# A change to a kernel

A Trainium2 kernel in raw Bass. Each change is traced through the code before it is run; then its result is given, and at the end why.

## The inputs

From the reference program:

~~~python
kernel_name = 'mk_cond_resid_d4_seqx_r4_8ca259'
~~~

The reference program's inputs, by name, type and shape:

~~~text
x: float32 [64, 64, 512]
itok_B_0_3: int32 [64]
itok_B_0_6: int32 [64]
itok_B_0_7: int32 [64]
itok_B_1_198: int32 [64]
L0_cond_W_base: float32 [512, 512]
L0_cond_Wt: float32 [512, 512]
L0_cond_A: float32 [4, 16, 512]
L0_cond_B_w: float32 [4, 512, 16]
L0_cond_Wp: float32 [512, 512]
L0_cond_scaling: float32 [4]
L1_cond_W: float32 [512, 512]
L1_cond_A: float32 [8, 16, 512]
L1_cond_Bm: float32 [8, 512, 16]
L1_cond_scalings: float32 [8]
L2_cond_weights: float32 [8, 64, 64]
L3_cond_weights: float32 [200, 64, 64]
~~~

## The kernel

This version passes the check below. Parts that the changes do not touch are left out, as marked.

~~~python
from contextlib import ExitStack
import concourse.bass as bass
from concourse import mybir
ALU = mybir.AluOpType
ACT = mybir.ActivationFunctionType
F32 = mybir.dt.float32
F32R = mybir.dt.float32r
I32 = mybir.dt.int32
PART = 128
BATCH = 64
SEQ = 64
D = 512
RANK = 16
E0 = 4
E1 = 8
E2 = 8
E3 = 200
KC = D // PART
PAIRS = BATCH * SEQ // PART
QUAD = 4
QUADS = PAIRS // QUAD
W3_FIRST = 12
W3_TURN = 4
CROSSED = 2
R0 = E0 * RANK
R1 = E1 * RANK
EF = E0 * E1
ZR = 4 * RANK
W2J = E2 * SEQ // PART
def wait(eng, sem, value):
    if not isinstance(value, int) or value > 0:
        eng.wait_ge(sem, value)
def build(nc, x, e0_ids, e1_ids, e2_ids, e3_ids, w_base, w_t, a0, b0, w_p, s0, w1, a1, b1, s1, w2, w3, out):
    ctx = ExitStack()
    with ctx:
        def sb(name, shape, dt=F32, of=ctx):
            return of.enter_context(nc.sbuf_tensor(name, shape, dt))
        def sem(name):
            return ctx.enter_context(nc.semaphore(name))
        v_table = nc.dram_tensor("v_table", [EF * RANK + R1, D], F32, kind="Internal").ap()
# ... lines 41 to 47 left out
        one = sb("one", [1, PART])
# ... lines 49 to 64 left out
        g01 = sb("g01", [PART, 2, KC, D], F32R)
        second = ExitStack()
        wb_sb = sb("wb_sb", [PART, KC, D], of=second)
        wt_sb = sb("wt_sb", [PART, KC, D], of=second)
        second.close()
        u_sel = [sb(f"u_sel{n}", [PART, KC, 2, ZR // 2]) for n in range(QUAD)]
# ... lines 71 to 73 left out
        third = ExitStack()
        wpT = sb("wpT", [PART, KC, D], of=third)
        third.close()
        yy = [sb(f"yy{u}", [PART, KC, 2, PART], F32R) for u in range(QUAD)]
        wb = sb("wb", [PART, 2, KC, D], F32R)
        g1 = sb("g1", [PART, 2, KC, D], F32R)
# ... lines 80 to 94 left out
        cross_sum = sb("cross_sum", [PART, R0])
        cross = sb("cross", [PART, 2, R0])
        v0g1_low = sb("v0g1_low", [R0, D])
        v0g1 = sb("v0g1", [PART, D])
# ... lines 99 to 109 left out
        y_ps = ctx.enter_context(nc.psum_tensor("y_ps", [PART, QUAD, D], F32))
        o_ps = [ctx.enter_context(nc.psum_tensor(f"o_ps{n}", [PART, D], F32)) for n in range(QUAD)]
        bank = [y_ps[:, 0, :], y_ps[:, 1, :], y_ps[:, 2, :], o_ps[2][:, :],
                o_ps[0][:, :], o_ps[1][:, :], y_ps[:, 3, :], o_ps[3][:, :]]
        ones_set = sem("ones_set")
        ident_set = sem("ident_set")
# ... lines 116 to 124 left out
        w3_in = [sem(f"w3_in{n}") for n in range(3)]
        w3_more = sem("w3_more")
        w1_plus, wb_plus = sem("w1_plus"), sem("wb_plus")
        b_scaled = sem("b_scaled")
        w3_plus = sem("w3_plus")
        setup_ps = sem("setup_ps")
        setup_act = sem("setup_act")
        setup_dve = sem("setup_dve")
        table_out = sem("table_out")
        iota_set, code_step, code_set, rows_set = sem("iota_set"), sem("code_step"), sem("code_set"), sem("rows_set")
        v_rows_set = sem("v_rows_set")
        w2_placed = sem("w2_placed")
        p_done, p_set = sem("p_done"), sem("p_set")
        x_in = [sem(f"x_in{h}") for h in range(2)]
        y_done, yh_set, yl_set = sem("y_done"), sem("yh_set"), sem("yl_set")
        yf_set = sem("yf_set")
        u_placed = sem("u_placed")
        z_done, z_set = sem("z_done"), sem("z_set")
        v_in = sem("v_in")
        v_done = sem("v_done")
        o_done, o_set, o_set_dve = sem("o_done"), sem("o_set"), sem("o_set_dve")
        o_out = [sem(f"o_out{h}") for h in range(2)]
        x_rows = x.rearrange("(n b) s d -> n (b s) d", b=2).rearrange("n p d -> p n d")
        out_rows = out.rearrange("(n b) s d -> n (b s) d", b=2).rearrange("n p d -> p n d")
        w3_flat = w3.rearrange("e c d -> (e c) d")
        ORDER = {"g1_0": 0, "g1_0d": 2, "g1_1": 1, "g1_2": 2, "g1_3": 6, "wpT_0": 0, "wpT_1": 1, "wpT_2": 2, "wpT_3": 6,
                 "a1T": 0, "a0T": 2, "w2T": 1, "vu": 6, "vuT": 0, "gu1T": 2, "v1": 1, "cross": 6,
                 "gu1": 2, "v0g1": 6,
                 "g01_0": 4, "g01_1": 5, "v_0": 1, "v_1": 2, "v_2": 0, "v_3": 6, "g01_2": 3, "g01_3": 7}
        ACT_STEPS = ["g1_0", "g1_0d", "g1_1", "wb_high_1", "g1_2", "g1_3", "wpT_0", "wb_high_2", "wpT_2", "a1T", "wb_high_3",
                     "vu", "v0T", "gu1T", "v1", "vuT", "gu1", "v0g1", "v0g1_both",
                     "g01_0", "g01_1", "g01_2", "g01_3"]
        DVE_STEPS = ["wb_high_0", "wb_high_0d", "wb_low_0", "g1_0", "g1_0d", "g1_1", "wb_low_1", "g1_2", "g1_3",
                     "wpT_1", "wb_low_2", "wpT_3", "a0T", "a1T", "w2T_0", "w2T", "wb_low_3",
                     "vuT", "cross_lows", "cross", "cross_even", "cross_odd", "v0g1",
                     "v_2", "v_1", "v_3", "v_0",
                     "g01_0", "g01_1", "g01_2", "g01_3"]
        ACT_DONE = {name: n + 1 for n, name in enumerate(ACT_STEPS)}
        DVE_DONE = {name: n + 1 for n, name in enumerate(DVE_STEPS)}
        place = {name: n for n, name in enumerate(ORDER)}
        def y_of(u):
            at = D // 2 * (u % 2)
            return y_ps[:, u // 2 * 2:u // 2 * 2 + 2, at:at + D // 2].rearrange("p b (k t) -> p b k t", k=KC)
        p_bank = y_ps[:, 1, 0:QUAD * SEQ]
        def crossed(i):
            return not isinstance(i, int) or i >= CROSSED
        def token_rows(i, u, b):
            at = SEQ * ((b + u) % 2 if crossed(i) else b)
            return slice(at, at + SEQ)
        last_halves = (o_ps[QUAD - 1][:, 0:D // 2], y_ps[:, 2, 0:D // 2])
        def y_count(i, u):
            return u + 1 if isinstance(i, int) and i == 0 else QUAD * i + (u + 2) % QUAD + 1
        def z_rows(u, b):
            at = SEQ // 2 * (2 * (u % 2) + (b + u // 2) % 2)
            return slice(at, at + SEQ // 2)
        def bank_of(name):
            return bank[ORDER[name]]
        block = ctx.enter_context(nc.Block())
        @block.sync
        def _(sp):
            w1_rows = w1.rearrange("(c p) (k d) -> p k c d", p=PART, d=PART)
            wb_rows = w_base.rearrange("(c p) d -> p c d", p=PART)
            wp_rows = w_p.rearrange("(c p) d -> p c d", p=PART)
            def load_wb(k):
                sp.dma_start(wb_sb[:, k, :], wb_rows[:, k, :]).then_inc(wb_in[k], 16)
            for k in range(KC):
                sp.dma_start(w1_sb[:, k, :, :], w1_rows[:, k, :, :]).then_inc(w1_in[k], 16)
                if k < 2:
                    load_wb(k)
            for h in range(2):
                sp.dma_start(wp_sb[:, 2 * h:2 * h + 2, :], wp_rows[:, 2 * h:2 * h + 2, :]).then_inc(wp_in[h], 16)
            load_wb(2)
            sp.dma_start(a1_sb[:, :], a1.rearrange("f r d -> (f r) d")).then_inc(a1_in, 16)
            sp.dma_start(a0_sb[:, :], a0.rearrange("e r d -> (e r) d")).then_inc(a0_in, 16)
# ... lines 199 to 205 left out
            def load(i, h):
                if isinstance(i, int) and i < 2:
                    wait(sp, y_done, 2 * i * (h + 1))
                else:
                    wait(sp, y_done, QUAD * (i - 1) + QUAD - 2 * h)
                sp.dma_start(x_raw[:, 2 * h:2 * h + 2, :],
                             x_rows[:, bass.ds(QUAD * i + 2 * h, 2), :]).then_inc(x_in[h], 16)
            def store_last(u):
                if u % 2 == 1 and u < QUAD - 1:
                    sp.wait_ge(o_set_dve, 2 * (QUADS - 1) + 1)
                else:
                    sp.wait_ge(o_set, 2 * (QUADS - 1) + (u + 1) // 2 + 1)
                sp.dma_start(out_rows[:, PAIRS - QUAD + u, :], o_sb[:, u, :]).then_inc(o_out[u // 2], 16)
            def store(i, h):
                sp.wait_ge(o_set, 2 * i + h + 1)
                sp.wait_ge(o_set_dve, 2 * i + h + 1)
                sp.dma_start(out_rows[:, bass.ds(QUAD * i + 2 * h, 2), :],
                             o_sb[:, 2 * h:2 * h + 2, :]).then_inc(o_out[h], 16)
# ... lines 224 to 235 left out
            store(0, 0)
            def turn(i, more=True):
                store(i - 1, 1)
                if more:
                    for h in (1, 0):
                        load(i + 2, h)
                store(i, 0)
            with sp.Fori(1, QUADS - 2) as i:
                turn(i)
            turn(QUADS - 2, more=False)
            store(QUADS - 2, 1)
            for u in range(QUAD - 1):
                store_last(u)
            for half in range(2):
                if half == 0:
                    sp.wait_ge(o_set_dve, 2 * QUADS)
                else:
                    sp.wait_ge(o_set, 2 * QUADS + 1)
                to = slice(D // 2 * half, D // 2 * half + D // 2)
                sp.dma_start(out_rows[:, PAIRS - 1, to], o_sb[:, QUAD - 1, to]).then_inc(o_out[1], 16)
            for h in range(2):
                sp.wait_ge(o_out[h], 16 * (QUADS - 1) + 32 + 16 * h)
        @block.gpsimd
        def _(pool):
# ... lines 260 to 270 left out
            def gather_w3(pairs):
                for j in pairs:
                    pool.indirect_dma_start(
                        out=w3_all[:, j, :], out_offset=None, in_=w3_flat,
                        in_offset=bass.IndirectOffsetOnAxis(ap=w3_rows[:, j:j + 1], axis=0)
                    ).then_inc(w3_in[min(j // QUAD, 2)] if j < W3_FIRST else w3_more, 16)
            def fetch_v(i):
                wait(pool, v_done, 2 * QUAD * i)
                for h in range(2):
                    pool.indirect_dma_start(
                        out=v_sel[:, h, :], out_offset=None, in_=v_table,
                        in_offset=bass.IndirectOffsetOnAxis(ap=v_rows[:, h, i:i + 1], axis=0)
                    ).then_inc(v_in, 16)
            def place_u(i, h):
                code = pool.value_load(ef_code2[0:1, bass.ds(QUAD // 2 * i + h, 1)], min_val=0, max_val=(E0 * E1) ** 4 - 1)
                for u in range(2):
                    for b in range(2):
                        at = 5 * (2 * u + b)
                        for part, e in ((0, (code >> at) & (E0 - 1)), (1, ((code >> (at + 2)) & (E1 - 1)) + E0)):
                            nc.gpsimd.tensor_copy(
                                u_sel[2 * h + u][:, :, b, RANK * part:RANK * part + RANK],
                                u_tab[:, :, bass.ds(e, 1), :].rearrange("p k a r -> p k (a r)")
                            ).then_inc(u_placed, 1)
            def plus_wb(k):
                pool.wait_ge(wb_in[k], 16)
                blk = wb_sb[:, k, PART * k:PART * k + PART]
                nc.gpsimd.tensor_tensor(blk, blk, ident[:, :], ALU.add).then_inc(wb_plus, 1)
# ... lines 298 to 314 left out
            def gather_turn(i):
                first = W3_FIRST + W3_TURN * i
                if first < PAIRS:
                    wait(pool, w3_more, 16 * W3_TURN * i)
                    gather_w3(range(first, first + W3_TURN))
            pool.wait_ge(z_done, 1)
# ... lines 321 to 337 left out
        def _(act):
            for n, t in enumerate((e0_ids, e1_ids, e2_ids, e3_ids)):
                act.dma_start(ids_row[:, n, :], t.partition_broadcast(1)).then_inc(ids_in, 16)
            def read(name, dst, src):
                act.wait_ge(setup_ps, place[name] + 1)
                nc.scalar.activation(dst, src, ACT.Copy).then_inc(setup_act, 1)
            def high(dst, src):
                nc.scalar.activation(dst, src, ACT.Copy).then_inc(setup_act, 1)
            def high_wb(k):
                act.wait_ge(wb_plus, k + 1)
                high(wb[:, 0, k, :], wb_sb[:, k, :])
            def read_g1(k):
                read(f"g1_{k}", g1[:, 0, k, :], bank_of(f"g1_{k}"))
            read("g1_0", g1[:, 0, 0, PART:], bank_of("g1_0")[:, PART:])
            read("g1_0d", g1[:, 0, 0, 0:PART], bank_of("g1_0d")[:, 0:PART])
            read_g1(1)
            high_wb(1)
            for k in range(2, KC):
                read_g1(k)
            read("wpT_0", wpT[:, 0, :], bank_of("wpT_0"))
            high_wb(2)
            read("wpT_2", wpT[:, 2, :], bank_of("wpT_2"))
            read("a1T", a1T[:, 0, :, :].rearrange("p k r -> p (k r)"), bank_of("a1T"))
            high_wb(3)
            read("vu", vu[:, :], bank_of("vu"))
            vuT = bank_of("vuT").rearrange("p (k m r) -> p k m r", k=KC, m=2)
            read("vuT", v0T[:, :, 0, :], vuT[:, :, 0, :])
            read("gu1T", gu1T[:, :], bank_of("gu1T"))
            read("v1", v1[:, :].rearrange("p (n s) -> p s n", s=KC),
                 bank_of("v1").rearrange("p (s n) -> p s n", s=KC))
            act.wait_ge(setup_dve, DVE_DONE["vuT"])
            read("vuT", u_tab[:, :, 0:E0, :].rearrange("p k e r -> p k (e r)"), vuT[:, :, 1, :])
            read("gu1", u_tab[:, :, E0:, :].rearrange("p k f r -> p k (f r)"),
                 bank_of("gu1").rearrange("p (k r) -> p k r", k=KC))
            def high_y(i, u):
                act.wait_ge(yf_set, y_count(i, u))
                wait(act, o_done, QUAD * (i - 1) + u + 1)
                nc.scalar.activation(yy[u][:, :, 0, :], y_all[u][:, :, :], ACT.Copy).then_inc(yh_set, 1)
            def copy_p(i):
                act.wait_ge(p_done, 2 * QUAD * (i + 1))
                wait(act, y_done, QUAD * i)
                if crossed(i):
                    nc.scalar.activation(p_now[:, :, :].rearrange("p (v w) d -> p w v d", w=2),
                                         y_ps[:, 1:3, 0:2 * SEQ].rearrange("p w (v d) -> p w v d", d=SEQ),
                                         ACT.Copy).then_inc(p_set, 1)
                else:
                    nc.scalar.activation(p_now[:, :, :], p_bank.rearrange("p (n d) -> p n d", d=SEQ),
                                         ACT.Copy).then_inc(p_set, 1)
            def copy_half_z(h):
                act.wait_ge(z_done, h + 1)
                nc.scalar.activation(z[:, h, :], y_ps[:, 0, SEQ * h:SEQ * h + SEQ], ACT.Copy).then_inc(z_set, 1)
            def copy_z(i, bank):
                act.wait_ge(z_done, i + 2)
                act.wait_ge(v_done, 2 * QUAD * i)
                nc.scalar.activation(z[:, :, :], bank[:, 0:2 * SEQ].rearrange("p (h t) -> p h t", h=2),
                                     ACT.Copy).then_inc(z_set, 1)
            def copy_out(i, u, by=None):
                if by is None:
                    act.wait_ge(o_done, QUAD * i + u + 1)
                else:
                    act.wait_ge(v_done, by)
                wait(act, o_out[u // 2], 16 * i)
                nc.scalar.activation(o_sb[:, u, :], o_ps[u][:, :], ACT.Copy).then_inc(o_set, 1)
            def turn(i, more=True):
                if more:
                    copy_p(i + 1)
                high_y(i, 3)
                copy_z(i, o_ps[0] if more else y_ps[:, 0, :])
                if more:
                    high_y(i + 1, 0)
                    copy_out(i, 0)
                    high_y(i + 1, 1)
                    copy_out(i, 2)
                    high_y(i + 1, 2)
            copy_p(0)
            read("v0g1", v0g1_low[:, :], bank_of("v0g1")[R0:, :])
            act.wait_ge(setup_dve, DVE_DONE["v0g1"])
            high(v0g1[R0:, :], v0g1[0:R0, :])
            def read_g01(k):
                read(f"g01_{k}", g01[:, 0, k, :], bank_of(f"g01_{k}"))
            high_y(0, 0)
            for k in range(2):
                read_g01(k)
            high_y(0, 1)
            for k in range(2, KC):
                read_g01(k)
            copy_half_z(0)
            copy_p(1)
            for u in range(2, QUAD):
                high_y(0, u)
            copy_half_z(1)
            for u in range(3):
                high_y(1, u)
            for u in (0, 2):
                copy_out(0, u, by=2 * QUAD)
            turn(1)
            with act.Fori(2, QUADS - 1) as i:
                turn(i)
            turn(QUADS - 1, more=False)
            copy_out(QUADS - 1, 0, by=2 * QUAD * QUADS)
            copy_out(QUADS - 1, 2)
            act.wait_ge(o_done, PAIRS + 1)
            act.wait_ge(o_out[1], 16 * (QUADS - 1))
            nc.scalar.activation(o_sb[:, QUAD - 1, D // 2:], last_halves[1], ACT.Copy).then_inc(o_set, 1)
        @block.vector
        def _(dve):
            def link(ins):
                steps[0] += 1
                ins.then_inc(code_step, 1)
                dve.wait_ge(code_step, steps[0])
            steps = [0]
            def find_w3_rows():
                dve.wait_ge(iota_set, 1)
                for b in range(2):
                    half = slice(SEQ * b, SEQ * b + SEQ)
                    plain = QUAD * CROSSED
                    link(nc.vector.tensor_scalar(lane64[half, :], lane[half, :], float(-SEQ * b), None, ALU.add))
                    link(nc.vector.scalar_tensor_tensor(
                        out=w3_rows[half, 0:plain], in0=ids[half, 3, 0:2 * plain].rearrange("p (j b) -> p b j", b=2)[:, b],
                        scalar=float(SEQ), in1=lane64[half, 0:plain], op0=ALU.mult, op1=ALU.add))
                    step = 3 - 2 * b
                    last = nc.vector.scalar_tensor_tensor(
                        out=w3_rows[half, plain:].rearrange("p (i c) -> p c i", c=2),
                        in0=ids[half, 3, 2 * plain:].rearrange("p (i c) -> p c i", c=4)[:, b:b + step + 1:step],
                        scalar=float(SEQ), in1=lane64[half, plain:].rearrange("p (i c) -> p c i", c=2),
                        op0=ALU.mult, op1=ALU.add)
                    if b == 0:
                        link(last)
                last.then_inc(rows_set, 1)
            def find_row_shift():
                dve.wait_ge(iota_set, 1)
                even = owner[:, :].rearrange("p (j two) -> p two j", two=2)[:, 0]
                link(nc.vector.tensor_tensor(is_e2[:, :], even[:, 0:2], even[:, 2:4], ALU.add))
                link(nc.vector.tensor_tensor(is_e[:, :], is_e2[:, 0:1], is_e2[:, 1:2], ALU.add))
                for g in range(4):
                    rows = slice(2 * RANK * g, 2 * RANK * g + 2 * RANK)
                    link(nc.vector.scalar_tensor_tensor(
                        out=row_shift[rows, :], in0=is_e[rows, :], scalar=float(RANK - EF * RANK), in1=lane[rows, 0:1],
                        op0=ALU.mult, op1=ALU.add))
                    link(nc.vector.tensor_scalar(row_shift[rows, :], row_shift[rows, :],
                                                 float(EF * RANK - RANK - 2 * RANK * g), None, ALU.add))
            def find_v_rows():
                dve.wait_ge(ids_set, 1)
# ... lines 481 to 485 left out
                for g in range(4):
                    rows = slice(2 * RANK * g, 2 * RANK * g + 2 * RANK)
                    step = 5 - 2 * (g % 2)
                    pick = ef_ids[rows, 2, :].rearrange("p (i c) -> p c i", i=QUADS)[:, g:g + step + 1:step]
# ... lines 490 to 493 left out
            def scale(n, b_in, b_sb, b_by, s_sb):
                dve.wait_ge(b_in, 32)
                nc.vector.tensor_tensor(b_by[:, :, :, :].rearrange("p s e r -> p e s r"), b_sb[:, :, :, :],
                                        s_sb[:, :].unsqueeze(2).unsqueeze(3).to_broadcast([PART, n, KC, RANK]),
                                        ALU.mult).then_inc(b_scaled, 1)
            def read(name, dst, src, in1, op):
                dve.wait_ge(setup_ps, place[name] + 1)
                nc.vector.tensor_tensor(dst, src, in1, op).then_inc(setup_dve, 1)
            def low(dst, src, high, ready):
                dve.wait_ge(setup_act, ACT_DONE[ready])
                nc.vector.tensor_tensor(dst, src, high.bitcast(F32), ALU.subtract).then_inc(setup_dve, 1)
            def read_low(name, dst, src, high):
                dve.wait_ge(setup_act, ACT_DONE[name])
                read(name, dst, src, high.bitcast(F32), ALU.subtract)
            def low_wb(k):
                if k == 0:
                    dve.wait_ge(setup_dve, DVE_DONE["wb_high_0d"])
                    nc.vector.tensor_tensor(wb[:, 1, 0, :], wb_sb[:, 0, :], wb[:, 0, 0, :].bitcast(F32),
                                            ALU.subtract).then_inc(setup_dve, 1)
                else:
                    low(wb[:, 1, k, :], wb_sb[:, k, :], wb[:, 0, k, :], f"wb_high_{k}")
            def low_g1(k):
                read_low(f"g1_{k}", g1[:, 1, k, :], bank_of(f"g1_{k}"), g1[:, 0, k, :])
# ... lines 517 to 519 left out
            for b in range(2):
                half = slice(SEQ * b, SEQ * b + SEQ)
                nc.vector.tensor_copy(ident2[half, :], ident[half, half]).then_inc(ident2_set, 1)
            find_row_shift()
            dve.wait_ge(wb_in[0], 16)
# ... lines 525 to 548 left out
            for to in (code_part[:, 1, 0:BATCH // 2], code_part[:, 2, 0:BATCH // 4], g_code[:, :]):
                two = src.rearrange("p (j b) -> p b j", b=2)
                last = nc.vector.scalar_tensor_tensor(out=to, in0=two[:, 1], scalar=step_of, in1=two[:, 0],
                                                      op0=ALU.mult, op1=ALU.add)
                src, step_of = to, step_of * step_of
# ... lines 554 to 557 left out
            def copy(name, dst, src):
                dve.wait_ge(setup_ps, place[name] + 1)
                nc.vector.tensor_copy(dst, src).then_inc(setup_dve, 1)
            copy("wpT_1", wpT[:, 1, :], bank_of("wpT_1"))
            low_wb(2)
            copy("wpT_3", wpT[:, 3, :], bank_of("wpT_3"))
            scale(E0, b0_in, b0_sb, b0_now, s0_sb)
            copy("a0T", a0T[:, :, :].rearrange("p k r -> p (k r)"), bank_of("a0T")[:, 0:KC * R0])
            read_low("a1T", a1T[:, 1, :, :].rearrange("p k r -> p (k r)"), bank_of("a1T"),
                     a1T[:, 0, :, :].rearrange("p k r -> p (k r)"))
            w2_bank = bank_of("w2T")[0:SEQ, :].rearrange("p (j g a) -> p g a j", j=W2J, g=E2)
            eye = ident[0:SEQ, 0:SEQ].rearrange("p (a j) -> p a j", j=W2J).unsqueeze(1).to_broadcast([SEQ, E2, SEQ // W2J, W2J])
            for b in range(2):
                read("w2T", w2T[SEQ * b:SEQ * b + SEQ, :, :].rearrange("p g (a j) -> p g a j", j=W2J), w2_bank, eye, ALU.add)
            low_wb(3)
            def copy_y(i, u):
                dve.wait_ge(y_done, QUAD * i + (QUAD if (u >= 2) == (isinstance(i, int) and i == 0) else 2))
                wait(dve, z_done, u // 2 + 1 if isinstance(i, int) and i == 1 else i + 1 if not isinstance(i, int) or i > 1 else 0)
                wait(dve, yl_set, QUAD * (i - 1) + u + 1)
                nc.vector.tensor_copy(y_all[u][:, :, :].rearrange("p k (b t) -> p b k t", b=2),
                                      y_of(u)).then_inc(yf_set, 1)
            def low_y(i, u):
                dve.wait_ge(yh_set, QUAD * i + u + 1)
                wait(dve, o_done, QUAD * (i - 1) + u + 1)
                nc.vector.tensor_tensor(yy[u][:, :, 1, :], y_all[u][:, :, :],
                                        yy[u][:, :, 0, :].bitcast(F32), ALU.subtract).then_inc(yl_set, 1)
            def add_w3(i, to=w3_now):
                if isinstance(i, int) and i < 3:
                    dve.wait_ge(w3_in[i], 16 * QUAD if i < 2 else 16 * (W3_FIRST - 2 * QUAD))
                else:
                    dve.wait_ge(w3_more, 16 * W3_TURN * (i - 2))
                if to is w3_now:
                    wait(dve, p_done, 2 * QUAD * i)
                nc.vector.tensor_tensor(to[:, :, :], w3_all[:, bass.ds(QUAD * i, QUAD), :], ident2[:, :].unsqueeze(1).to_broadcast([PART, QUAD, SEQ]),
                                        ALU.add).then_inc(w3_plus, 1)
            def load_g(i):
                return dve.value_load(g_code[0:1, bass.ds(i, 1)], min_val=0, max_val=E2 ** (2 * QUAD) - 1)
            def place_w2(i, to=w2_sel, code=None, pairs=range(QUAD)):
                if to is w2_sel:
                    wait(dve, p_done, 2 * QUAD * i)
                if code is None:
                    code = load_g(i)
                for u in pairs:
                    for b in range(2):
                        g = (code >> (3 * (2 * u + b))) & (E2 - 1)
                        rows = token_rows(i, u, b)
                        nc.vector.tensor_copy(to[rows, u, :],
                                              w2T[rows, bass.ds(g, 1), :].rearrange("p a c -> p (a c)")
                                              ).then_inc(w2_placed, 1)
            def copy_out(i, u, by=None):
                if by is None:
                    dve.wait_ge(o_done, QUAD * i + u + 1)
                else:
                    dve.wait_ge(v_done, by)
                wait(dve, o_out[u // 2], 16 * i)
                nc.vector.tensor_copy(o_sb[:, u, :], o_ps[u][:, :]).then_inc(o_set_dve, 1)
            def turn(i, ahead=True, more=True):
                copy_out(i - 1, 3)
                low_y(i, 3)
                if more:
                    for u in (2, 3, 0, 1):
                        copy_y(i + 1, u)
                if ahead:
                    place_w2(i + 2)
                    add_w3(i + 2)
                if more:
                    low_y(i + 1, 0)
                    copy_out(i, 1)
                    low_y(i + 1, 1)
                    low_y(i + 1, 2)
            dve.wait_ge(setup_dve, DVE_DONE["w2T"])
            dve.wait_ge(code_set, 1)
            scale(E1, b1_in, b1_sb, b1_by, s1_sb)
            place_w2(0)
            next_code = load_g(1)
            place_w2(1, w2_next, next_code, range(0, 2))
            dve.wait_ge(setup_act, ACT_DONE["v0T"])
            vuT = bank_of("vuT").rearrange("p (k m r) -> p k m r", k=KC, m=2)
            read("vuT", v0T[:, :, 1, :], vuT[:, :, 0, :], v0T[:, :, 0, :].bitcast(F32), ALU.subtract)
            dve.wait_ge(ident2_set, 2)
            add_w3(0)
            place_w2(1, w2_next, next_code, range(2, QUAD))
            copy("cross", cross_sum[:, :], bank_of("cross")[:, R0:2 * R0])
            dve.wait_ge(setup_dve, DVE_DONE["cross_lows"])
            read("cross", cross_sum[:, :], bank_of("cross")[:, 0:R0], cross_sum[:, :], ALU.add)
            dve.wait_ge(setup_dve, DVE_DONE["cross"])
            nc.vector.tensor_tensor(cross[:, 0, :], cross_sum[:, :], is_e[:, :].to_broadcast([PART, R0]),
                                    ALU.mult).then_inc(setup_dve, 1)
            dve.wait_ge(setup_dve, DVE_DONE["cross_even"])
            nc.vector.tensor_tensor(cross[:, 1, :], cross_sum[:, :], cross[:, 0, :],
                                    ALU.subtract).then_inc(setup_dve, 1)
            add_w3(1, w3_next)
# ... lines 650 to 652 left out
            for u in range(2):
                copy_y(0, u)
            low_y(0, 0)
            dve.wait_ge(setup_act, ACT_DONE["v0g1_both"])
            for g in (2, 1, 3, 0):
                read(f"v_{g}", v_tab[:, g, :], bank_of(f"v_{g}"), v0g1[:, :], ALU.add)
            def low_g01(t):
                read_low(f"g01_{t}", g01[:, 1, t, :], bank_of(f"g01_{t}"), g01[:, 0, t, :])
            for k in range(KC):
                low_g01(k)
            low_y(0, 1)
            for u in range(2, QUAD):
                copy_y(0, u)
            for u in range(2, QUAD):
                low_y(0, u)
            place_w2(2)
            for u in (2, 3, 0, 1):
                copy_y(1, u)
            add_w3(2)
            for u in range(3):
                low_y(1, u)
            copy_out(0, 1, by=2 * QUAD)
            turn(1)
            with dve.Fori(2, QUADS - 2) as i:
                turn(i)
            turn(QUADS - 2, ahead=False)
            turn(QUADS - 1, ahead=False, more=False)
            copy_out(QUADS - 1, 1)
            dve.wait_ge(o_done, PAIRS)
            dve.wait_ge(o_out[1], 16 * (QUADS - 1))
            nc.vector.tensor_copy(o_sb[:, QUAD - 1, 0:D // 2], last_halves[0]).then_inc(o_set_dve, 1)
        @block.tensor
        def _(pe):
            def free_bank(name):
                last = None
                for before in list(ORDER)[:place[name]]:
                    if ORDER[before] == ORDER[name]:
                        last = before
                if last in ACT_DONE:
                    pe.wait_ge(setup_act, ACT_DONE[last])
                if last in DVE_DONE:
                    pe.wait_ge(setup_dve, DVE_DONE[last])
            def mm(dst, lhsT, rhs, start, stop):
                return nc.tensor.matmul(dst, lhsT, rhs, start=start, stop=stop)
            def gu1T_part(chunks):
                for k in chunks:
                    for a, b in ((0, 0), (0, 1), (1, 0)):
                        last = mm(bank_of("gu1T"), a1T[:, a, k, :], wb[:, b, k, :],
                                  k == 0 and a == b == 0, k == KC - 1 and a == 1)
                return last
            def flip(name, src, chunks, rows=PART):
                for k in range(chunks):
                    last = nc.tensor.transpose(bank_of(name)[:, rows * k:rows * k + rows],
                                               src[:, PART * k:PART * k + PART], ident[0:rows, 0:rows])
                last.then_inc(setup_ps, 1)
            def g01_part(k, t, parts):
                for a, b in parts:
                    last = mm(bank_of(f"g01_{t}"), wb[:, a, k, PART * t:PART * t + PART], g1[:, b, k, :],
                              k == 0 and a == b == 0, k == KC - 1 and a == 1)
                return last
            def g01_high():
                pe.wait_ge(setup_act, ACT_DONE["g1_0d"])
                pe.wait_ge(setup_dve, DVE_DONE["wb_high_0"])
                for t in (1, 2, 3, 0):
                    if t == 0:
                        pe.wait_ge(setup_dve, DVE_DONE["wb_high_0d"])
                    g01_part(0, t, ((0, 0),))
            def g01_step(k, blocks=range(KC)):
                pe.wait_ge(setup_dve, max(DVE_DONE["g1_0d" if k == 0 else f"g1_{k}"], DVE_DONE[f"wb_low_{k}"]))
                for t in blocks:
                    last = g01_part(k, t, ((0, 1), (1, 0)) if k == 0 else ((0, 0), (0, 1), (1, 0)))
                    if k == KC - 1:
                        last.then_inc(setup_ps, 1)
            def keep_warm(count):
                for _ in range(count):
                    nc.tensor.transpose(o_ps[3][:, 0:PART], ident[:, :], ident[:, :])
            pe.wait_ge(ident_set, 1)
            keep_warm(9)
            def flip_w1(k):
                pe.wait_ge(w1_plus, k + 1)
                for c in range(KC):
                    last = nc.tensor.transpose(bank_of(f"g1_{k}")[:, PART * c:PART * c + PART],
                                               w1_sb[:, k, c, :], ident[:, :])
                last.then_inc(setup_ps, 1)
# ... lines 737 to 746 left out
            pe.wait_ge(ids_f_set, 2)
            mm(y_ps[:, 3, 0:4 * BATCH], ones_row[:, :], ids_f[:, :, :].rearrange("p n b -> p (n b)"),
               True, True).then_inc(ids_spread, 1)
            flip_w1(2)
            g01_step(1)
# ... lines 752 to 809 left out
            def token_ready(i):
                pe.wait_ge(w2_placed, 2 * QUAD * (i + 1))
                pe.wait_ge(w3_plus, i + 1)
            def token_mix(i):
                w2_of, w3_of = (w2_next, w3_next) if isinstance(i, int) and i == 1 else (w2_sel, w3_now)
                for u in range(QUAD):
                    for b in range(2):
                        rows, to = token_rows(i, u, b), slice(SEQ * b, SEQ * b + SEQ)
                        out_p = (y_ps[to, 1 + u % 2, SEQ * (u // 2):SEQ * (u // 2) + SEQ] if crossed(i)
                                 else p_bank[to, SEQ * u:SEQ * u + SEQ])
                        mm(out_p, w2_of[rows, u, :], w3_of[rows, u, :], True, True).then_inc(p_done, 1)
            def mix_ready(i, h):
                pe.wait_ge(x_in[h], 16 * (i + 1))
                pe.wait_ge(p_set, i + 1)
            def mix(h):
                for u in range(2 * h, 2 * h + 2):
                    for k in range(KC):
                        for half in range(2):
                            to = slice(SEQ * half, SEQ * half + SEQ)
                            col = D // 2 * (u % 2) + SEQ * k
                            d = PART * k + SEQ * half
                            for b in range(2):
                                rows = slice(SEQ * b, SEQ * b + SEQ)
                                last = mm(y_ps[to, 2 * h + b, col:col + SEQ], x_raw[rows, u, d:d + SEQ], p_now[rows, u, :],
                                          True, True)
                    last.then_inc(y_done, 1)
            def apply(i, u, first=False, behind_v=False, ready=None):
                pe.wait_ge(yl_set, QUAD * i + u + 1)
                for k in range(KC):
                    if first:
                        pe.wait_ge(setup_dve, DVE_DONE[f"g01_{k}"])
                    mm(o_ps[u][:, :], yy[u][:, k, 0, :], g01[:, 0, k, :], k == 0 and not behind_v, False)
                    mm(o_ps[u][:, :], yy[u][:, k, 0, :], g01[:, 1, k, :], False, False)
                    if k == KC - 1 and ready is not None:
                        ready()
                    last = mm(o_ps[u][:, :], yy[u][:, k, 1, :], g01[:, 0, k, :], False, behind_v and k == KC - 1)
                last.then_inc(o_done, 1)
            def v_ready(i):
                pe.wait_ge(z_set, i + 2)
                pe.wait_ge(v_in, 16 * 2 * (i + 1))
                wait(pe, o_set, 2 * i)
                wait(pe, o_set_dve, 2 * i)
            def add_v(opened, whole=QUAD):
                for u in range(QUAD):
                    for b in range(2):
                        rows, to = z_rows(u, b), slice(SEQ * b, SEQ * b + SEQ)
                        if u >= whole:
                            mm(last_halves[0][to, :], z[rows, u // 2, :], v_sel[rows, u // 2, 0:D // 2], True, False)
                            mm(last_halves[1][to, :], z[rows, u // 2, :], v_sel[rows, u // 2, D // 2:], True, False).then_inc(v_done, 1)
                            continue
                        mm(o_ps[u][to, :], z[rows, u // 2, :], v_sel[rows, u // 2, :],
                           u >= opened, u < opened).then_inc(v_done, 1)
            def place_ready(i):
                pe.wait_ge(u_placed, 4 * QUAD * (i + 1))
            def next_ready(i):
                pe.wait_ge(yf_set, QUAD * i + QUAD)
                token_ready(i + 1)
            def reduce(bank, h, ready=None):
                for k in range(KC):
                    if k == KC - 1 and ready is not None:
                        ready()
                    for u in range(2 * h, 2 * h + 2):
                        for b in range(2):
                            done = mm(bank[z_rows(u, b), SEQ * h:SEQ * h + SEQ], u_sel[u][:, k, b, :],
                                      y_all[u][:, k, SEQ * b:SEQ * b + SEQ], k == 0, k == KC - 1)
                return done
            def burst(i):
                token_mix(i + 1)
                place_ready(i)
                for h in range(2):
                    pe.wait_ge(x_in[h], 16 * (i + 2))
                pe.wait_ge(o_set, 2 * i - 1)
                reduce(o_ps[0], 0)
                reduce(o_ps[0], 1, lambda: pe.wait_ge(p_set, i + 2)).then_inc(z_done, 1)
                mix(1)
                mix(0)
                v_ready(i)
                add_v(0)
            def outputs(i, ready=None):
                for u in range(QUAD):
                    apply(i, u, behind_v=True, ready=ready if u == QUAD - 1 else None)
            pe.wait_ge(setup_act, ACT_DONE["v1"])
            token_ready(0)
            token_mix(0)
            free_bank("v0g1")
            pe.wait_ge(setup_dve, DVE_DONE["g1_3"])
            for k in range(KC):
                both = (0, v0T[:, k, :, :].rearrange("p h r -> p (h r)"), PART)
                high = (1, v0T[:, k, 0, :], R0)
                for b, lhsT, n in ((high, both) if k == KC - 1 else (both, high)):
                    last = mm(bank_of("v0g1")[0:n, :], lhsT, g1[:, b, k, :], k == 0 and b == 0, k == KC - 1 and b == 0)
            last.then_inc(setup_ps, 1)
            pe.wait_ge(setup_act, ACT_DONE["gu1"])
            mix_ready(0, 0)
            mix(0)
            g01_step(3, range(0, 2))
            pe.wait_ge(yf_set, 2)
            pe.wait_ge(setup_dve, DVE_DONE["cross_odd"])
            for g in range(E1 // 2):
                free_bank(f"v_{g}")
            for g in range(E1 // 2):
                rows = slice(2 * RANK * g, 2 * RANK * g + 2 * RANK)
                mm(bank_of(f"v_{g}"), cross[rows, :, :].rearrange("p f r -> p (f r)"), v1[rows, :],
                   True, True).then_inc(setup_ps, 1)
            g01_step(3, range(2, KC))
            pe.wait_ge(u_placed, 4 * 2)
# ... lines 916 to 923 left out
            for u in range(2):
                apply(0, u, first=True)
            pe.wait_ge(yf_set, QUAD)
            place_ready(0)
# ... lines 928 to 933 left out
            mix(0)
            apply(0, 2, first=True)
            v_ready(0)
            add_v(3)
            apply(0, 3, behind_v=True, ready=lambda: next_ready(1))
            burst(1)
            with pe.Fori(1, QUADS - 2) as i:
# ... lines 941 to 947 left out
            pe.wait_ge(o_set, 2 * (QUADS - 1))
            apply(QUADS - 1, 0)
            v_ready(QUADS - 1)
            add_v(1, whole=QUAD - 1)
            for u in range(1, QUAD - 1):
                apply(QUADS - 1, u, behind_v=True)
            pe.wait_ge(yl_set, PAIRS)
            for half in range(2):
                to = slice(D // 2 * half, D // 2 * half + D // 2)
                for k in range(KC):
                    for a, g in ((0, 0), (0, 1), (1, 0)):
                        last = mm(last_halves[half], yy[QUAD - 1][:, k, a, :], g01[:, g, k, to],
                                  False, k == KC - 1 and a == 1)
                last.then_inc(o_done, 1)
_INS = ['x', 'itok_B_0_3', 'itok_B_0_6', 'itok_B_0_7', 'itok_B_1_198',
        'L0_cond_W_base', 'L0_cond_Wt', 'L0_cond_A', 'L0_cond_B_w', 'L0_cond_Wp', 'L0_cond_scaling',
        'L1_cond_W', 'L1_cond_A', 'L1_cond_Bm', 'L1_cond_scalings', 'L2_cond_weights', 'L3_cond_weights']
def kernel(**inputs):
# ... lines 966 to 971 left out
    for name in _INS:
        a = _np.ascontiguousarray(inputs[name])
        arrays[f"in_{name}_dram"] = a
        args.append(nc.dram_tensor(f"in_{name}_dram", a.shape, _mybir.dt.from_np(a.dtype), kind="ExternalInput").ap())
    args.append(nc.dram_tensor("out_dram", (BATCH, SEQ, D), F32, kind="ExternalOutput").ap())
# ... lines 977 to 980 left out
~~~

## The check

Each version is built for the chip and then run in the instruction-level simulator with its race detector on. The run must end, and the outputs must be finite and agree with the reference within bounds. A version can fail by a data race, a semaphore race, a deadlock, NaN or inf, wrong values, a read of memory that it has not written, or a refusal by the build. The simulator fills memory that was never written with NaN and refuses most reads of bytes that still belong to an earlier tile.

## Change 1, to the kernel above

~~~diff
--- before.py
+++ after.py
@@ -143,6 +143,7 @@
         v_in = sem("v_in")
         v_done = sem("v_done")
         o_done, o_set, o_set_dve = sem("o_done"), sem("o_set"), sem("o_set_dve")
+        o_half = sem("o_half")
         o_out = [sem(f"o_out{h}") for h in range(2)]
         x_rows = x.rearrange("(n b) s d -> n (b s) d", b=2).rearrange("n p d -> p n d")
         out_rows = out.rearrange("(n b) s d -> n (b s) d", b=2).rearrange("n p d -> p n d")
@@ -174,6 +175,8 @@
         last_halves = (o_ps[QUAD - 1][:, 0:D // 2], y_ps[:, 2, 0:D // 2])
         def y_count(i, u):
             return u + 1 if isinstance(i, int) and i == 0 else QUAD * i + (u + 2) % QUAD + 1
+        def o_count(i, u):
+            return QUAD * i + u + 1 if isinstance(i, int) and i in (-1, 0, QUADS - 1) else QUAD * i + u // 2 * 2 + 2
         def z_rows(u, b):
             at = SEQ // 2 * (2 * (u % 2) + (b + u // 2) % 2)
             return slice(at, at + SEQ // 2)
@@ -371,7 +374,7 @@
                  bank_of("gu1").rearrange("p (k r) -> p k r", k=KC))
             def high_y(i, u):
                 act.wait_ge(yf_set, y_count(i, u))
-                wait(act, o_done, QUAD * (i - 1) + u + 1)
+                wait(act, o_done, o_count(i - 1, u))
                 nc.scalar.activation(yy[u][:, :, 0, :], y_all[u][:, :, :], ACT.Copy).then_inc(yh_set, 1)
             def copy_p(i):
                 act.wait_ge(p_done, 2 * QUAD * (i + 1))
@@ -393,22 +396,23 @@
                                      ACT.Copy).then_inc(z_set, 1)
             def copy_out(i, u, by=None):
                 if by is None:
-                    act.wait_ge(o_done, QUAD * i + u + 1)
+                    act.wait_ge(o_done, o_count(i, u))
                 else:
                     act.wait_ge(v_done, by)
                 wait(act, o_out[u // 2], 16 * i)
                 nc.scalar.activation(o_sb[:, u, :], o_ps[u][:, :], ACT.Copy).then_inc(o_set, 1)
-            def turn(i, more=True):
+            def turn(i, more=True, behind=True):
                 if more:
                     copy_p(i + 1)
+                if behind:
+                    copy_out(i - 1, 2)
+                    high_y(i, 2)
                 high_y(i, 3)
                 copy_z(i, o_ps[0] if more else y_ps[:, 0, :])
                 if more:
                     high_y(i + 1, 0)
                     copy_out(i, 0)
                     high_y(i + 1, 1)
-                    copy_out(i, 2)
-                    high_y(i + 1, 2)
             copy_p(0)
             read("v0g1", v0g1_low[:, :], bank_of("v0g1")[R0:, :])
             act.wait_ge(setup_dve, DVE_DONE["v0g1"])
@@ -430,7 +434,7 @@
                 high_y(1, u)
             for u in (0, 2):
                 copy_out(0, u, by=2 * QUAD)
-            turn(1)
+            turn(1, behind=False)
             with act.Fori(2, QUADS - 1) as i:
                 turn(i)
             turn(QUADS - 1, more=False)
@@ -578,7 +582,7 @@
                                       y_of(u)).then_inc(yf_set, 1)
             def low_y(i, u):
                 dve.wait_ge(yh_set, QUAD * i + u + 1)
-                wait(dve, o_done, QUAD * (i - 1) + u + 1)
+                wait(dve, o_done, o_count(i - 1, u))
                 nc.vector.tensor_tensor(yy[u][:, :, 1, :], y_all[u][:, :, :],
                                         yy[u][:, :, 0, :].bitcast(F32), ALU.subtract).then_inc(yl_set, 1)
             def add_w3(i, to=w3_now):
@@ -606,13 +610,15 @@
                                               ).then_inc(w2_placed, 1)
             def copy_out(i, u, by=None):
                 if by is None:
-                    dve.wait_ge(o_done, QUAD * i + u + 1)
+                    dve.wait_ge(o_done, o_count(i, u))
                 else:
                     dve.wait_ge(v_done, by)
                 wait(dve, o_out[u // 2], 16 * i)
                 nc.vector.tensor_copy(o_sb[:, u, :], o_ps[u][:, :]).then_inc(o_set_dve, 1)
-            def turn(i, ahead=True, more=True):
+            def turn(i, ahead=True, more=True, behind=True):
                 copy_out(i - 1, 3)
+                if behind:
+                    low_y(i, 2)
                 low_y(i, 3)
                 if more:
                     for u in (2, 3, 0, 1):
@@ -624,7 +630,6 @@
                     low_y(i + 1, 0)
                     copy_out(i, 1)
                     low_y(i + 1, 1)
-                    low_y(i + 1, 2)
             dve.wait_ge(setup_dve, DVE_DONE["w2T"])
             dve.wait_ge(code_set, 1)
             scale(E1, b1_in, b1_sb, b1_by, s1_sb)
@@ -672,7 +677,7 @@
             for u in range(3):
                 low_y(1, u)
             copy_out(0, 1, by=2 * QUAD)
-            turn(1)
+            turn(1, behind=False)
             with dve.Fori(2, QUADS - 2) as i:
                 turn(i)
             turn(QUADS - 2, ahead=False)
@@ -885,9 +890,25 @@
                 mix(0)
                 v_ready(i)
                 add_v(0)
+            def apply_halves(i, two, closes, ready=None):
+                for k in range(KC):
+                    for a, g in ((0, 0), (0, 1), (1, 0)):
+                        ends = k == KC - 1 and a == 1
+                        if ends and ready is not None:
+                            ready()
+                        for half in range(2):
+                            u, of = two[half], slice(SEQ * half, SEQ * half + SEQ)
+                            last = mm(o_ps[u][:, :], yy[u][of, k, a, :], g01[of, g, k, :], False, ends and closes)
+                            if ends:
+                                last.then_inc(o_done if closes else o_half, 1)
             def outputs(i, ready=None):
-                for u in range(QUAD):
-                    apply(i, u, behind_v=True, ready=ready if u == QUAD - 1 else None)
+                for u in (0, 2):
+                    for n in range(2):
+                        pe.wait_ge(yl_set, QUAD * i + u + n + 1)
+                    apply_halves(i, (u, u + 1), False)
+                for u in (0, 2):
+                    pe.wait_ge(o_half, QUAD * (i - 1) + u + 2)
+                    apply_halves(i, (u + 1, u), True, ready if u == 2 else None)
             pe.wait_ge(setup_act, ACT_DONE["v1"])
             token_ready(0)
             token_mix(0)
~~~

### Trace

1. The hunks, in order.
   - New semaphore `o_half`.
   - New helper `o_count(i, u)`: exact counts for i in -1, 0, QUADS-1; otherwise rounded up to a pair.
   - ACT: `high_y` and `copy_out` wait on `o_count`. In `turn`, `copy_out(i,2)` and `high_y(i+1,2)` move to the next turn, after its `copy_p`; `turn(1, behind=False)`.
   - DVE: `low_y` and `copy_out` wait on `o_count`; `low_y(i+1,2)` moves into the next turn, after `copy_out(i-1,3)`; `turn(1, behind=False)`.
   - PE: `outputs` becomes `apply_halves`, with 64-row matmuls on `yy`, `g01` and `o_ps[0..3]`.

2. Sizes: PAIRS = 32, QUADS = 8. Does `apply_halves` still compute the full product? Phase one with `two=(0,1)`: rows 0-63 of `yy[0]` go to `o_ps[0]`, and rows 64-127 of `yy[1]` to `o_ps[1]`. Phase two with `(1,0)`: rows 0-63 of `yy[1]` go to `o_ps[1]`, rows 64-127 of `yy[0]` to `o_ps[0]`. Pair (2,3) is alike. Each bank receives both halves of each of 4 chunks and each of 3 (a,g) terms exactly once. All have start False over what `add_v(0)` opened with `u >= opened` true, and stop is set only on a bank's last matmul. The sum is complete.

3. Operands: lhsT is [64,128] and rhs [64,512], both starting at partition 0 or 64, with output [128,512] in one bank. The Trainium skill's TensorE page takes row position from where the operands start, at 0/32/64/96, so these are legal positions. The F32R types are those of `apply`.

4. Do different row tiles write one bank at once? The Trainium skill's PSUM page says two TensorE writes from different row tiles into one bank and quadrant collide, and software must order them.
   - Inside a pair, half 0 and half 1 go to different banks.
   - From phase one to phase two, `o_ps[0]` moves from rows 0-63 to 64-127. Between stands `pe.wait_ge(o_half, QUAD * (i - 1) + u + 2)`. At i=1: u=0 waits 2, u=2 waits 4. Phase one posts two per pair, 4 per call, so at i=1 pair (0,1) brings it to 2 and pair (2,3) to 4. At i=3 the calls before left 8, and the waits are 10 and 12. At i=6 they are 22 and 24.
   - The increments hang on the matmuls themselves, and the Trainium skill's TensorE page has matmuls completing in program order, so the first two increments are the pair waited for.

5. Is `add_v(0)` followed by phase one a collision? `z_rows`: u=0 rows 0 and 32; u=1 rows 64 and 96; u=2 rows 32 and 0; u=3 rows 96 and 64. Even u lies in rows 0-63 and odd u in rows 64-127. Phase one uses rows 0-63 for u=0,2 and rows 64-127 for u=1,3, which cover the same row groups. They likely do not collide: the Trainium skill's PSUM page gives the collision for row tiles of one tiling mode, and here 32-row matmuls are followed by 64-row ones.

6. `o_done` counts. At i=1 the start value is 4 (four `apply(0,u)`). Pair (1,0) brings 6 and pair (3,2) brings 8. `o_count(1,0)` = `o_count(1,1)` = 6; `o_count(1,2)` = `o_count(1,3)` = 8. Is `yy[0]` free at 6? Its last read is the second matmul of the closing pair, which posts the sixth increment. `o_count(0,u)` = u+1 matches single `apply`; `o_count(7,u)` = 28+u+1 matches the single applies at the end; `o_count(-1,u)` is at most 0 and skipped by `wait`. Inside the dynamic loops the argument is not an int: ACT reaches `o_count(i)` for i up to 6 and never 7, so the paired form is right.

7. Order of the counted copies. `o_set`: (0,0), (0,2), (1,0), then turn 2 gives (1,2), (2,0), and so on; turn 7 gives (6,2), then the tail (7,0), (7,2). The sequence is the old one, so `2*i+h+1` keeps its meaning. `yh_set` and `yl_set`: `high_y(1,0..2)` before turn 1, (1,3) in turn 1, (2,0), (2,1), then (2,2), (2,3) in turn 2. Order 0,1,2,3 persists, and DVE has the same.

8. Can the delayed `copy_out(i-1,2)` deadlock? At i=2 ACT first runs `copy_p(3)`, needing `p_done` 32 from `token_mix(3)`, the start of `burst(2)`, and `y_done` 12 from `burst(1)`. `token_mix(3)` needs no `o_set`. `burst(2)` then waits `o_set` 3, which is `copy_out(1,0)` in ACT turn 1. `reduce` waits `p_set` 4 from `copy_p(3)`. `v_ready(2)` waits `o_set` 4, now `copy_out(1,2)` in ACT turn 2 ahead of `copy_z(2)`, needing `o_done` 8 from `outputs(1)`, earlier on PE. No cycle. SP: `store(1,1)` waits `o_set` 4 before `load(4,...)`; that x is needed only by `burst(3)`. `copy_out(1,2)` itself waits `o_out[1]` 16 from `store(0,1)`, with `o_set` 2.

9. Does the `ready` call, now before both closing increments of pair (3,2), wait on them? `next_ready(i+1)` asks `yf_set` through `copy_y(i+1)` and `token_ready(i+2)`. DVE turn i reaches these after `copy_out(i-1,3)` (o_done 4i), `low_y(i,2)` and `low_y(i,3)` (o_done 4i); `place_w2(i+2)` waits `p_done` from `token_mix(i+1)`. None asks o_done beyond 4i. The `yl_set` waits in `outputs` likewise rest on those `low_y`. The loop body that calls `outputs` is left out and not guessed at.

10. Does delaying `low_y(i,2)` expose `y_all[2]`? `copy_y(i+1,2)` waits `yl_set` 4i+3, which is `low_y(i,2)`, now just before it in DVE turn i; `low_y` waits `yh_set` 4i+3. Closed. `yy[2]` rewriting waits `o_done` 4i, after both closing reads.

11. Bank readers: the late ACT read of `o_ps[2]` runs while PE in `burst` writes `y_ps` and `o_ps[0]`; `add_v` into `o_ps[2]` sits behind `o_set` 2i. DVE `copy_out(i,1)` at 4i+2 overlaps only writes to `o_ps[2]` and `o_ps[3]`. Tail: `pe.wait_ge(o_set, 14)` is met by `copy_out(6,2)` in ACT turn 7, which needs `o_done` 28.

12. Weighing: no fault found. The riskiest new access is the phase-two write of a bank from the opposite row half, closed by the `o_half` wait; the left-out PE loop lines keep some doubt. The version is expected to pass.

Verdict before the run: it passes the check (chance of passing: 86 in 100).

### Result

The version passed the check. It also gave the right result on a Trainium2 chip.

## Why change 1 passed

A near version failed with a data race:

~~~text
PsumBankConflict: PSUM bank conflict (core 0): PE WRITE(o_ps1) and the earlier PE WRITE(o_ps1) both use PSUM bank 5, partitions 0-31, and nothing orders them: the earlier instruction is PE instruction #503 and engine PE is only synchronized with PE instructions through #429. PSUM collision: two Tensor Engine matmuls from different row tiles (stationary operands at SBUF partitions 64 and 0, tiling mode 64x128) write the same PSUM bank quadrant (partitions 0-127 and 0-127) without ordering. The PE array runs different row tiles of one tiling mode concurrently; on trn2 this is NRT error 1004 (PSUM_COLLISION) at 4 or more fp32 columns per matmul and silently wrong sums at 1-2 columns.
[cut]
~~~

From that version to this one (the hunks that bear on the fault; 9 others are left out):

~~~diff
--- before.py
+++ after.py
@@ -144,4 +144,5 @@
         v_done = sem("v_done")
         o_done, o_set, o_set_dve = sem("o_done"), sem("o_set"), sem("o_set_dve")
+        o_half = sem("o_half")
         o_out = [sem(f"o_out{h}") for h in range(2)]
         x_rows = x.rearrange("(n b) s d -> n (b s) d", b=2).rearrange("n p d -> p n d")
@@ -886,22 +891,23 @@
                 v_ready(i)
                 add_v(0)
-            def apply_two(i, h, ready=None):
-                two = (2 * h, 2 * h + 1)
-                for u in two:
-                    pe.wait_ge(yl_set, QUAD * i + u + 1)
+            def apply_halves(i, two, closes, ready=None):
                 for k in range(KC):
                     for a, g in ((0, 0), (0, 1), (1, 0)):
-                        closes = k == KC - 1 and a == 1
-                        if closes and ready is not None:
+                        ends = k == KC - 1 and a == 1
+                        if ends and ready is not None:
                             ready()
-                        for cross in range(2):
-                            for half in range(2):
-                                u, of = two[(half + cross) % 2], slice(SEQ * half, SEQ * half + SEQ)
-                                last = mm(o_ps[u][:, :], yy[u][of, k, a, :], g01[of, g, k, :], False, closes and cross == 1)
-                                if closes and cross == 1:
-                                    last.then_inc(o_done, 1)
+                        for half in range(2):
+                            u, of = two[half], slice(SEQ * half, SEQ * half + SEQ)
+                            last = mm(o_ps[u][:, :], yy[u][of, k, a, :], g01[of, g, k, :], False, ends and closes)
+                            if ends:
+                                last.then_inc(o_done if closes else o_half, 1)
             def outputs(i, ready=None):
-                for h in range(2):
-                    apply_two(i, h, ready=ready if h == 1 else None)
+                for u in (0, 2):
+                    for n in range(2):
+                        pe.wait_ge(yl_set, QUAD * i + u + n + 1)
+                    apply_halves(i, (u, u + 1), False)
+                for u in (0, 2):
+                    pe.wait_ge(o_half, QUAD * (i - 1) + u + 2)
+                    apply_halves(i, (u + 1, u), True, ready if u == 2 else None)
             pe.wait_ge(setup_act, ACT_DONE["v1"])
             token_ready(0)
~~~

The likeliest place to break is the order in which the 64-row matmuls write one PSUM bank. A bank must receive both row halves: rows 0-63 of `yy[0]` and rows 64-127 of `yy[0]` both add into `o_ps[0]`. The Trainium skill's PSUM page says that two TensorE writes from different row tiles into one bank and quadrant collide, and that software must order them. Issue order does not do this.

Here `apply_halves` sends its two halves to two different banks. The call that crosses over runs only after `pe.wait_ge(o_half, QUAD * (i - 1) + u + 2)`. Phase one puts two increments per pair on its closing matmuls: at i=1 the pairs bring `o_half` to 2 and 4, which are the values waited for. Matmuls complete in program order, so these increments cover every earlier write of that phase.

The near version's `apply_two` ran `for cross in range(2)` inside each (a, g) term. It therefore wrote one bank from one row half and soon after from the other, with no wait between. The message names two PE writes of `o_ps1`, stationary operands at partitions 64 and 0, with PE synchronized only through #429 while the earlier write is #503. The pair is likely two such matmuls of `apply_two`; the message gives no source line.

The trace in hindsight. The forecast was right. Step 4 decided it, and its `o_half` counts recompute: 2 and 4 at i=1, 10 and 12 at i=3, 22 and 24 at i=6.

Step 11 is false where it says `copy_out(i,1)` "overlaps only writes to `o_ps[2]` and `o_ps[3]`". In a turn with `ahead`, that copy stands after `add_w3(i + 2)` and `low_y(i + 1, 0)`, while `next_ready(i+1)` asks DVE for nothing later than `add_w3(i + 2)`. In `burst(i+1)` the first wait that covers the copy is the one on `o_set_dve` in `v_ready(i+1)`, after `token_mix`, `reduce` and `mix`. If `burst(i+1)` follows `outputs(i)` in the left-out loop body, writes to `y_ps` and `o_ps[0]` can therefore run beside it. These are other banks than `o_ps[1]`, so the place still closes.

Step 8's "earlier on PE" for `outputs(1)` rested on the left-out PE loop body. Step 5's occupied-rows argument was inference. The pass settles the first for the simulator; on the second it shows only that no report was raised, and the chip run gave the right result.

To carry over. When a matmul's contraction is split into row tiles of one tiling mode that add into one PSUM bank, check that a completion wait or an explicit drain stands between the writes from different row tiles, and where it is a wait, recount its semaphore per call.
